# A change to a kernel

A Trainium2 kernel in raw Bass. Each change is traced through the code before it is run; then its result is given, and at the end why.

## The inputs

From the reference program:

~~~python
kernel_name = 'mk_vit_tower_d1_tok_img1024_r4_f1b3a9'
~~~

The reference program's inputs, by name, type and shape:

~~~text
x: float32 [32, 3, 96, 96]
L0_tok_W: float32 [256, 768]
L0_tok_b: float32 [256]
L0_tok_class_token: float32 [1, 1, 256]
L0_tok_pos_embedding: float32 [1, 37, 256]
L0_attn_ln1_w: float32 [256]
L0_attn_ln1_b: float32 [256]
L0_attn_q_w: float32 [256, 256]
L0_attn_q_b: float32 [256]
L0_attn_k_w: float32 [256, 256]
L0_attn_k_b: float32 [256]
L0_attn_v_w: float32 [256, 256]
L0_attn_v_b: float32 [256]
L0_attn_o_w: float32 [256, 256]
L0_attn_o_b: float32 [256]
L0_attn_ln2_w: float32 [256]
L0_attn_ln2_b: float32 [256]
L0_attn_fc_w: float32 [1024, 256]
L0_attn_fc_b: float32 [1024]
L0_attn_proj_w: float32 [256, 1024]
L0_attn_proj_b: float32 [256]
L0_ffn_gate_w: float32 [16, 256]
L0_ffn_Wg: float32 [16, 1024, 256]
L0_ffn_Wu: float32 [16, 1024, 256]
L0_ffn_Wd: float32 [16, 256, 1024]
L0_ffn_Sg: float32 [512, 256]
L0_ffn_Su: float32 [512, 256]
L0_ffn_Sd: float32 [256, 512]
~~~

## The kernel

This version passes the check below. Parts that the changes do not touch are left out, as marked.

~~~python
from contextlib import ExitStack
import numpy as np
import concourse.bass as bass
from concourse import mybir
P = 128
IMAGES, GRID, PATCH_K = 32, 36, 768
SEQ = GRID + 1
T = IMAGES * SEQ
TILES = -(-T // P)
TP = TILES * P
D = 256
KC = D // P
TKC = PATCH_K // P
H, HD = 16, 16
HH = H // 2
MLP = 1024
MC = MLP // P
E = 16
C = int(T * 2.0 / E)
HC = C // 2
SH = 512
SC = SH // P
ROW = D + E
BASE = SEQ + 2
BITS = 30
NOWHERE = 4096.0
PAIRS = MC // 2
WGU = 2 * KC * MLP
WEX = WGU + MC * D
EPS = 1e-5
COL_LN1W, COL_LN1B, COL_LN2W, COL_LN2B, COL_FCB = 0, 2, 4, 6, 8
COLS = 16
B_QKV, B_O, B_PROJ, BIASES = 0, 3 * D, 4 * D, 5 * D
PARTS = (0, 32, 64)
BP = PARTS[-1] + 1
K_ID, K_TRI = 0, P
K_CHUNK = 2 * P
K_PART = K_CHUNK + TILES * E
K_LIM = K_PART + TILES * E
K_IOTA = K_LIM + TILES * E
KCOLS = K_IOTA + HC
# ... lines 42 to 45 left out
ALU = mybir.AluOpType
ACT = mybir.ActivationFunctionType
AX = mybir.AxisListType.X
class Step:
    def __init__(self, i, c):
        self.i, self.c, self.par = i, c, c % 2
    @property
    def n(self):
        return self.i * 2 + self.c
    @property
    def half(self):
        return self.i + self.c // 2
    def off(self, k):
        return Step(self.i, self.c + k)
    def times(self, per, plus):
        return self.i * (2 * per) + (self.c * per + plus)
def vit_tower(nc, patches, sel, wtok, base, wqkv, bias, wo, wfc, wproj, cols, gate,
              wsh, wsd, wex, consts, out):
    with ExitStack() as ctx:
        def sb(name, shape, dt=F32):
            return ctx.enter_context(nc.sbuf_tensor(name, shape, dt))
        def sem(name):
            return ctx.enter_context(nc.semaphore(name))
        bank = [ctx.enter_context(nc.psum_tensor(f"bank{n}", [P, 512], F32)) for n in range(8)]
        ps_tok, ps_tr, ps_qk, ps_v, ps_o = bank[0], bank[1], bank[2], bank[3], bank[4]
        ps_fc, ps_proj = (bank[5], bank[6]), bank[7]
        ps_num = bank[0][:, D:D + HH * HD]
        ps_xn, ps_y = bank[3][:, D:2 * D], bank[7][:, D:2 * D]
        ps_logit, ps_count, ps_prefix, ps_slot = bank[0], bank[1], bank[0], bank[1][:, E:5 * E]
        ps_shared = (bank[2], bank[3], bank[5], bank[6])
        ps_sd = [bank[b][:, h * D:(h + 1) * D] for b in (4, 7, 5, 6) for h in range(2)]
        ps_gate, ps_up, ps_down = (bank[2], bank[5]), (bank[3], bank[6]), (bank[4], bank[7])
        ps_xt, ps_ot = bank[0], bank[1]
        rows = nc.dram_tensor("token_rows", (TP, ROW), F32).ap()
        kst = sb("kst", [P, KCOLS])
        ident = kst[:, K_ID:K_ID + P]
        colc = sb("colc", [P, COLS])
        nhalf = sb("nhalf", [P, 1])
        tri_b = sb("tri_b", [P, P], BF16)
        ones_b = sb("ones_b", [P, P], BF16)
        wtok_s = sb("wtok_s", [P, TKC, D])
        base_s = sb("base_s", [BASE, D])
        wqkv_s = sb("wqkv_s", [P, KC, 3 * D])
        bias_s = sb("bias_s", [BP, BIASES], BF16)
        wo_s = sb("wo_s", [P, KC, D])
        wfc_s = sb("wfc_s", [P, KC, MLP])
        wproj_s = sb("wproj_s", [P, MC, D])
        gate_s = sb("gate_s", [P, KC, E])
        wsh_s = sb("wsh_s", [P, KC, 2 * SH])
        wsd_s = sb("wsd_s", [P, SC, D])
        wex_s = [sb(f"wex_s{b}", [P, WEX]) for b in range(2)]
        patch_s = [sb(f"patch_s{b}", [P, TKC, P]) for b in range(2)]
        sel_s = [sb(f"sel_s{b}", [BASE, P]) for b in range(2)]
        h_all = sb("h_all", [P, TILES, D])
        x_all = sb("x_all", [P, TILES, D])
        hx = sb("hx", [P, D])
        stats = sb("stats", [P, 3, 6])
        mv = sb("mv", [P, 3, 2])
        tmp = sb("tmp", [P, 6])
        rstd = sb("rstd", [P, 4])
        xh = [sb(f"xh{b}", [P, D]) for b in range(2)]
        x2 = [sb(f"x2{b}", [P, D]) for b in range(2)]
        y_s = [sb(f"y_s{b}", [P, D]) for b in range(2)]
        xnT = sb("xnT", [P, KC, P])
        x2T = sb("x2T", [P, KC, P])
        attnT = sb("attnT", [P, KC, P])
        hidT = sb("hidT", [P, MC, P])
        neg = sb("neg", [P, 2 * D])
        expo = sb("expo", [P, 2 * D])
        qk = [sb(f"qk{b}", [P, 2 * D]) for b in range(2)]
        vx = [sb(f"vx{b}", [P, HD, H]) for b in range(2)]
        scratch = sb("scratch", [P, SC * TP])
        prod = [scratch[:, g * HH * D:(g + 1) * HH * D] for g in range(2)]
        raw, rest = (scratch[0:BP, x * BIASES:(x + 1) * BIASES] for x in range(2))
        qkt = sb("qkt", [P, H, H])
        num = sb("num", [P, HH, HD])
        den = sb("den", [P, H])
        rden = sb("rden", [P, H])
        attn = sb("attn", [P, D])
        yT = sb("yT", [P, KC, TP])
        mx = sb("mx", [P, TILES])
        score = sb("score", [P, TILES, E])
        sums = sb("sums", [P, TILES])
        cand = sb("cand", [P, E], I32)
        flip = sb("flip", [P, E], I32)
        cmp = sb("cmp", [P, TILES, E], BF16)
        ge = sb("ge", [P, TILES, 2, E], BF16)
        gef = sb("gef", [P, 2, TILES, E])
        pos = sb("pos", [P, TILES, E])
        pos2 = sb("pos2", [P, TILES, E])
        cgt = sb("cgt", [P, E])
        onehot = [sb(f"onehot{b}", [P, TILES, 2, HC], BF16) for b in range(2)]
        digits = sb("digits", [P, TILES, E, 4], BF16)
        slotf = sb("slotf", [HC, E, 4])
        warm = sb("warm", [1, 1])
        slot = sb("slot", [HC, E, 2], U32)
        gel_sh = sb("gel_sh", [P, 512])
        hshT = scratch[:].rearrange("p (m t) -> p m t", m=SC)
        o_init = [sb(f"o_init{b}", [P, D]) for b in range(2)]
        slot_g = [sb(f"slot_g{b}_{k}", [HC, 1], U32) for b in range(2) for k in range(2)]
        slot_s = [sb(f"slot_s{b}_{k}", [HC, 1], U32) for b in range(2) for k in range(2)]
        weight = [sb(f"weight{b}_{k}", [HC, 1]) for b in range(2) for k in range(2)]
        xg = [sb(f"xg{b}_{k}", [HC, ROW]) for b in range(2) for k in range(2)]
        taken = 0
        def part(n):
            nonlocal taken
            taken += n
            assert taken <= SC * TP
            return scratch[:, taken - n:taken]
        xgT = [part(KC * C).rearrange("p (k c) -> p k c", k=KC) for _ in range(2)]
        gel = [part(2 * C) for _ in range(2)]
        hexT = part(MC * C).rearrange("p (m c) -> p m c", m=MC)
        eoT = part(KC * C).rearrange("p (k c) -> p k c", k=KC)
        eo = [part(D)[0:HC] for _ in range(4)]
        w_in = {n: sem(f"in_{n}") for n in ("bias", "consts", "tok", "qkv", "o", "fc", "proj", "moe")}
        patch_in = [sem(f"patch_in{b}") for b in range(2)]
        gu_in = [sem(f"gu_in{b}") for b in range(2)]
        dn_in = [sem(f"dn_in{b}") for b in range(2)]
        y_out = [sem(f"y_out{b}") for b in range(2)]
        score_out = sem("score_out")
        init_out = [sem(f"init_out{b}") for b in range(2)]
        ones_made, casts_made, bias_made = sem("ones_made"), sem("casts_made"), sem("bias_made")
        tok_done, h_copied = sem("tok_done"), sem("h_copied")
        a_stats, a_rstd, x0_made, xh_made = sem("a_stats"), sem("a_rstd"), sem("x0_made"), sem("xh_made")
        xh_turned, xnT_made = sem("xh_turned"), sem("xnT_made")
        qk_done, v_done, neg_made, exp_made, v_made = sem("qk_done"), sem("v_done"), sem("neg_made"), sem("exp_made"), sem("v_made")
        qk_made, attn_made = sem("qk_made"), sem("attn_made")
        prod_made, num_done = sem("prod_made"), sem("num_done")
        attn_turned, attnT_made, o_done = sem("attn_turned"), sem("attnT_made"), sem("o_done")
        x1_made, c_stats, c_rstd, x2_made = sem("x1_made"), sem("c_stats"), sem("c_rstd"), sem("x2_made")
        x2_turned, x2T_made = sem("x2_turned"), sem("x2T_made")
        fc_done, hid_made = sem("fc_done"), sem("hid_made")
        proj_done, hx_made, h2_made = sem("proj_done"), sem("hx_made"), sem("h2_made")
        f_stats, f_rstd, y_made = sem("f_stats"), sem("f_rstd"), sem("y_made")
        y_turned, yT_made = sem("y_turned"), sem("yT_made")
        v_passed, p_passed = sem("v_passed"), sem("p_passed")
        v_chain, p_chain = sem("v_chain"), sem("p_chain")
        logits_done, centred, exps_made, scores_made = sem("logits_done"), sem("centred"), sem("exps_made"), sem("scores_made")
        cmp_made, counted = sem("cmp_made"), sem("counted")
        split_made, prefixed = sem("split_made"), sem("prefixed")
        digits_made, hot_made, slots_done, slots_made = sem("digits_made"), sem("hot_made"), sem("slots_done"), sem("slots_made")
        sgu_done, sgel_made, shid_made = sem("sgu_done"), sem("sgel_made"), sem("shid_made")
        sd_done, init_made = sem("sd_done"), sem("init_made")
        slot_copied = sem("slot_copied")
        row_in = [sem(f"row_in{b}") for b in range(2)]
        x_turned, xgT_made = sem("x_turned"), sem("xgT_made")
        egu_done, egel_made, ehid_made = sem("egu_done"), sem("egel_made"), sem("ehid_made")
        down_done, eoT_made, e_turned, eo_made = sem("down_done"), sem("eoT_made"), sem("e_turned"), sem("eo_made")
        scattered, weight_made = sem("scattered"), sem("weight_made")
        block = ctx.enter_context(nc.Block())
        SPAN = 2 * P
        SHARED = [(lo, m) for lo in range(0, TP, SPAN) for m in range(SC)]
        EARLY = 3
        FILL = [4 * (len(SHARED) - EARLY) * r // BITS for r in range(BITS + 1)]
        HIDE = {r: [j for j in range(EARLY, len(SHARED))
                    if min(q for q in range(BITS) if FILL[q + 1] >= 4 * (j - EARLY + 1)) + 2 == r]
                for r in range(BITS + 2)}
        @block.sync
        def _(sp):
            def load_patch(s):
                sp.dma_start(patch_s[s.par][:], patches[s.n]).then_inc(patch_in[s.par], 16)
                sp.dma_start(sel_s[s.par][:], sel[s.n]).then_inc(patch_in[s.par], 16)
            load_patch(Step(0, 0))
            sp.dma_start(wtok_s[:], wtok).then_inc(w_in["tok"], 16)
            sp.dma_start(base_s[:], base).then_inc(w_in["tok"], 16)
            load_patch(Step(0, 1))
            sp.dma_start(wo_s[:], wo).then_inc(w_in["o"], 16)
            sp.dma_start(wfc_s[:], wfc).then_inc(w_in["fc"], 16)
            sp.dma_start(wproj_s[:], wproj).then_inc(w_in["proj"], 16)
            def load_gu(s, e):
                sp.dma_start(wex_s[s.par][:, 0:WGU], wex[e, :, 0:WGU]).then_inc(gu_in[s.par], 16)
            def load_dn(s, e):
                sp.dma_start(wex_s[s.par][:, WGU:WEX], wex[e, :, WGU:WEX]).then_inc(dn_in[s.par], 16)
            def store_y(s):
                sp.wait_ge(y_made, s.times(1, 1))
                sp.dma_start(rows[bass.ds(s.n * P, P), 0:D], y_s[s.par][:]).then_inc(y_out[s.par], 16)
            def next_patch(s):
                sp.wait_ge(tok_done, s.times(1, -1))
                load_patch(s)
# ... lines 225 to 253 left out
        def _(gp):
            gp.memset(bias_s[:], 0.0)
            gp.memset(nhalf[:], -0.5)
            gp.memset(ones_b[:], 1.0)
            gp.memset(warm[:], 0.0).then_inc(ones_made, 1)
            gp.wait_ge(ones_made, 1)
            def inverse_root(k, var, base_count):
                gp.sem_inc(p_passed, 1)
                gp.tensor_scalar(tmp[:, k:k + 1], var, EPS, None, ALU.add).then_inc(p_chain, 1)
                gp.wait_ge(p_chain, base_count(1))
                return gp.tensor_tensor(rstd[:, k:k + 1], tmp[:, k:k + 1], nhalf[:], ALU.pow)
            def norm_c(s, at):
                gp.wait_ge(c_stats, s.times(1, 1))
                inverse_root(1, mv[:, 1, 1:2], at).then_inc(c_rstd, 1)
            def norm_a(s, at):
                gp.wait_ge(a_stats, s.times(1, 1))
                gp.wait_ge(xh_made, s.times(1, 0))
                inverse_root(0, mv[:, 0, 1:2], at).then_inc(p_chain, 1)
                gp.wait_ge(p_chain, at(2))
                gp.tensor_tensor(tmp[:, 4:5], rstd[:, 0:1], rstd[:, 0:1], ALU.mult).then_inc(p_chain, 1)
                gp.wait_ge(p_chain, at(3))
                gp.tensor_tensor(tmp[:, 5:6], tmp[:, 4:5], mv[:, 0, 1:2], ALU.mult).then_inc(p_chain, 1)
                gp.wait_ge(p_chain, at(4))
                inverse_root(3, tmp[:, 5:6], lambda k: at(4 + k)).then_inc(a_rstd, 1)
            def norm_f(s, at):
                gp.wait_ge(f_stats, s.times(1, 1))
                inverse_root(2, mv[:, 2, 1:2], at).then_inc(f_rstd, 1)
            def sum_hx(s):
                gp.wait_ge(x1_made, s.times(1, 1))
                gp.wait_ge(h2_made, s.times(1, 0))
                gp.tensor_tensor(hx[:], h_all[:, s.n, :], x_all[:, s.n, :], ALU.add).then_inc(hx_made, 1)
            for t in range(3):
                norm_a(Step(0, t), lambda k, t=t: 5 * t + k)
            def turn(s):
                at = lambda k: s.times(7, 8 + k)
                norm_c(s.off(-1), at)
                sum_hx(s.off(-1))
                norm_a(s.off(2), lambda k: at(1 + k))
                norm_f(s.off(-1), lambda k: at(6 + k))
            with gp.Fori(0, 3) as i:
                turn(Step(i, 1))
                turn(Step(i, 2))
            turn(Step(0, 7))
            count = 8 + 7 * 8
            for c in (TILES - 2, TILES - 1, TILES):
                s = Step(0, c - 1)
                norm_c(s, lambda k: count + k)
                sum_hx(s)
                norm_f(s, lambda k: count + 1 + k)
                count += 2
            def gather(s, first):
                gp.wait_ge(slot_copied, s.times(2, 2))
                if not first:
                    gp.wait_ge(x_turned, s.times(1, -1))
                    gp.wait_ge(weight_made, s.times(2, -2))
                for k in range(2):
                    b = 2 * s.par + k
                    gp.sem_inc(p_passed, 1)
                    gp.indirect_dma_start(xg[b][:], None, rows, bass.IndirectOffsetOnAxis(slot_g[b][:], 0))\
                      .then_inc(row_in[s.par], 16)
            def scatter(s):
                gp.wait_ge(eo_made, s.times(2, 2))
                for k in range(2):
                    b = 2 * s.par + k
                    if k or not (isinstance(s.n, int) and s.n == 0):
                        gp.wait_ge(scattered, s.times(32, 16 * k))
                    gp.sem_inc(p_passed, 1)
                    gp.indirect_dma_start(out, bass.IndirectOffsetOnAxis(slot_s[b][:], 0), eo[b], None,
                                          compute_op=ALU.add).then_inc(scattered, 16)
            for b in range(2):
                gp.wait_ge(y_out[b], 16 * TILES // 2)
            gp.wait_ge(score_out, 16)
            gather(Step(0, 0), True)
            gather(Step(0, 1), True)
            for b in range(2):
                gp.wait_ge(init_out[b], 16 * TILES // 2)
            with gp.Fori(0, E // 2 - 1) as i:
                for u in (1, 2):
                    gather(Step(i, u + 1), False)
                    scatter(Step(i, u - 1))
            scatter(Step(0, E - 2))
            scatter(Step(0, E - 1))
            gp.wait_ge(scattered, 32 * E)
        @block.scalar
        def _(act):
            for q in PARTS:
                act.dma_start(raw[q:q + 1, :], bias).then_inc(w_in["bias"], 16)
            act.dma_start(kst[:], consts).then_inc(w_in["consts"], 16)
            act.dma_start(colc[:], cols).then_inc(w_in["consts"], 16)
            act.dma_start(wqkv_s[:], wqkv).then_inc(w_in["qkv"], 16)
            def copy_h(s):
                act.wait_ge(tok_done, s.times(1, 1))
                act.activation(h_all[:, s.n, :], ps_tok[:, 0:D], ACT.Copy).then_inc(h_copied, 1)
            def scale_xh(s):
                act.wait_ge(x0_made, s.times(1, 1))
                act.activation(xh[s.par][:], x_all[:, s.n, :], ACT.Copy, scale=rstd[:, 3:4]).then_inc(xh_made, 1)
            def affine(dst, src, w, b):
                for k in range(KC):
                    last = act.activation(dst[:, k, :], src[:, k * P:(k + 1) * P], ACT.Identity,
                                          scale=colc[:, w + k:w + k + 1], bias=colc[:, b + k:b + k + 1])
                return last
            def turn_xn(s):
                act.wait_ge(xh_turned, s.times(1, 1))
                affine(xnT, ps_xn, COL_LN1W, COL_LN1B).then_inc(xnT_made, 1)
            def parts_qk(s):
                act.wait_ge(qk_done, s.times(1, 1))
                act.wait_ge(qk_made, s.times(1, 0))
                act.activation(neg[:], ps_qk[:], ACT.Relu, scale=-1.0).then_inc(neg_made, 1)
                act.wait_ge(neg_made, s.times(1, 1))
                act.activation(expo[:], neg[:], ACT.Exp, scale=-1.0).then_inc(exp_made, 1)
            def copy_v(s):
                act.wait_ge(v_done, s.times(1, 1))
                act.activation(vx[s.par][:].rearrange("p e h -> p (e h)"), ps_v[:, 0:D], ACT.Copy).then_inc(v_made, 1)
            def turn_attn(s):
                act.wait_ge(attn_turned, s.times(1, 1))
                act.activation(attnT[:].rearrange("p k t -> p (k t)"), ps_tr[:, 0:D], ACT.Copy).then_inc(attnT_made, 1)
            def turn_x2(s):
                act.wait_ge(x2_turned, s.times(1, 1))
                affine(x2T, ps_tr, COL_LN2W, COL_LN2B).then_inc(x2T_made, 1)
            def gelu(s):
                for g in range(2):
                    act.wait_ge(fc_done, s.times(2, g + 1))
                    for k in range(4):
                        m = 4 * g + k
                        last = act.activation(hidT[:, m, :], ps_fc[g][:, k * P:(k + 1) * P], ACT.Gelu,
                                              bias=colc[:, COL_FCB + m:COL_FCB + m + 1])
                    last.then_inc(hid_made, 1)
            def turn_y(s):
                act.wait_ge(y_turned, s.times(1, 1))
                act.activation(yT[:, :, bass.ds(s.n * P, P)], ps_y.rearrange("p (k t) -> p k t", k=KC),
                               ACT.Copy).then_inc(yT_made, 1)
            act.wait_ge(w_in["consts"], 32)
            copy_h(Step(0, 0))
            scale_xh(Step(0, 0))
            copy_h(Step(0, 1))
            turn_xn(Step(0, 0))
            parts_qk(Step(0, 0))
            copy_v(Step(0, 0))
            scale_xh(Step(0, 1))
            def turn(s, prev, nxt, third):
                if nxt:
                    turn_xn(s.off(1))
                if prev:
                    turn_attn(s.off(-1))
                if nxt:
                    parts_qk(s.off(1))
                    copy_v(s.off(1))
                if prev:
                    turn_x2(s.off(-1))
                if third:
                    copy_h(s.off(2))
                if prev:
                    gelu(s.off(-1))
                if third:
                    scale_xh(s.off(2))
                if prev:
                    turn_y(s.off(-1))
            def gelu_shared(j):
                act.wait_ge(sgu_done, j + 1)
                if j >= 2:
                    act.wait_ge(shid_made, j - 1)
                act.activation(gel_sh[:, (j % 2) * SPAN:(j % 2 + 1) * SPAN], ps_shared[j % 4][:, 0:SPAN],
                               ACT.Gelu).then_inc(sgel_made, 1)
            turn(Step(0, 0), False, True, True)
            with act.Fori(0, 3) as i:
                turn(Step(i, 1), True, True, True)
                turn(Step(i, 2), True, True, True)
            turn(Step(0, 7), True, True, True)
            turn(Step(0, 8), True, True, False)
            turn(Step(0, 9), True, False, False)
            s9 = Step(0, TILES - 1)
            turn_attn(s9)
            gelu_shared(0)
            gelu_shared(1)
            turn_x2(s9)
            gelu(s9)
            gelu_shared(2)
            act.activation(warm[:], warm[:], ACT.Exp)
            turn_y(s9)
            act.wait_ge(centred, 1)
            act.activation(score[:], score[:], ACT.Exp).then_inc(exps_made, 1)
            for j in range(EARLY, len(SHARED)):
                gelu_shared(j)
            def turn_x(s):
                act.wait_ge(x_turned, s.times(1, 1))
                act.activation(xgT[s.par].rearrange("p k c -> p (k c)"), ps_xt[:, 0:KC * C],
                               ACT.Copy).then_inc(xgT_made, 1)
            def gelu_e(s, p):
                act.wait_ge(egu_done, s.times(PAIRS, p + 1))
                act.activation(gel[p % 2], ps_gate[p % 2][:, 0:2 * C], ACT.Gelu).then_inc(egel_made, 1)
            def copy_eoT(s):
                act.wait_ge(down_done, s.times(1, 1))
                for k in range(KC):
                    last = act.activation(eoT[:, k, :], ps_down[k][:, 0:C], ACT.Copy)
                last.then_inc(eoT_made, 1)
            def expert(s, first, last):
                gelu_e(s, 0)
                if not first:
                    copy_eoT(s.off(-1))
                gelu_e(s, 1)
                gelu_e(s, 2)
                if not last:
                    turn_x(s.off(1))
                gelu_e(s, 3)
            turn_x(Step(0, 0))
            expert(Step(0, 0), True, False)
            with act.Fori(0, E // 2 - 1) as i:
                expert(Step(i, 1), False, False)
                expert(Step(i, 2), False, False)
            expert(Step(0, E - 1), False, True)
            copy_eoT(Step(0, E - 1))
        @block.vector
        def _(ve):
            ve.wait_ge(w_in["bias"], 16 * len(PARTS))
            ve.wait_ge(ones_made, 1)
            step = 0
            for n, q in enumerate(PARTS):
                for k in range(n + 1):
                    src = raw if k == 0 else rest
                    ve.tensor_copy(bias_s[q:q + 1, :], src[q:q + 1, :]).then_inc(bias_made, 1)
                    step += 1
                    if k < n:
                        ve.wait_ge(bias_made, step)
                        ve.tensor_tensor(rest[q:q + 1, :], src[q:q + 1, :], bias_s[q:q + 1, :], ALU.subtract).then_inc(bias_made, 1)
                        step += 1
                        ve.wait_ge(bias_made, step)
            ve.wait_ge(w_in["consts"], 32)
            ve.tensor_copy(tri_b[:], kst[:, K_TRI:K_TRI + P]).then_inc(casts_made, 1)
            def moments(k, src, at, done):
                ve.sem_inc(v_passed, 1)
                ve.bn_stats(stats[:, k, :], src).then_inc(v_chain, 1)
                ve.wait_ge(v_chain, at(1))
                ve.sem_inc(v_passed, 1)
                ve.bn_aggr(mv[:, k, :], stats[:, k, :]).then_inc(done, 1)
            def heads(ap, g):
                return ap.rearrange("p (h d) -> p h d", d=HD)[:, g * HH:(g + 1) * HH]
            def qk_product(s, g):
                q = heads(qk[s.par][:, 0:D], g).unsqueeze(2).to_broadcast([P, HH, H, HD])
                k = qk[s.par][:, D:2 * D].rearrange("p (j d) -> p j d", d=HD).unsqueeze(1).to_broadcast([P, HH, H, HD])
                ve.tensor_tensor(prod[g].rearrange("p (h j d) -> p h j d", h=HH, j=H), q, k, ALU.mult).then_inc(v_chain, 1)
            def qk_sum(s, g, at):
                ve.wait_ge(v_chain, at)
                ve.tensor_reduce(qkt[:, g * HH:(g + 1) * HH, :], prod[g].rearrange("p (h j d) -> p h j d", h=HH, j=H),
                                 AX, ALU.add).then_inc(v_chain, 1)
            def v_product_pe(s, at):
                ve.wait_ge(v_made, s.times(1, 1))
                ve.wait_ge(v_chain, at)
                a = qkt[:, HH:, :].rearrange("p h j -> p j h").unsqueeze(3).to_broadcast([P, H, HH, HD])
                v = vx[s.par][:].rearrange("p e j -> p j e").unsqueeze(2).to_broadcast([P, H, HH, HD])
                ve.tensor_tensor(prod[1].rearrange("p (j h e) -> p j h e", j=H, h=HH), a, v, ALU.mult).then_inc(prod_made, 1)
            def v_product(s, at):
                ve.wait_ge(v_chain, at)
                a = qkt[:, 0:HH, :].unsqueeze(2).to_broadcast([P, HH, HD, H])
                v = vx[s.par][:].unsqueeze(1).to_broadcast([P, HH, HD, H])
                ve.tensor_tensor(prod[0].rearrange("p (h e j) -> p h e j", h=HH, e=HD), a, v, ALU.mult).then_inc(v_chain, 1)
            def v_sum(s, at):
                ve.wait_ge(v_chain, at)
                ve.tensor_reduce(num[:], prod[0].rearrange("p (h e j) -> p h e j", h=HH, e=HD), AX, ALU.add).then_inc(v_chain, 1)
            def divide(s, g, src):
                return ve.tensor_tensor(heads(attn[:], g), src, rden[:, g * HH:(g + 1) * HH].unsqueeze(2).to_broadcast([P, HH, HD]),
                                        ALU.mult)
            def a_moments(s, at):
                ve.wait_ge(h_copied, s.times(1, 1))
                moments(0, h_all[:, s.n, :], at, a_stats)
            def a_scale(s):
                ve.wait_ge(a_rstd, s.times(1, 1))
                ve.wait_ge(a_stats, s.times(1, 1))
                ve.tensor_scalar(x_all[:, s.n, :], h_all[:, s.n, :], mv[:, 0, 0:1], rstd[:, 0:1],
                                 ALU.subtract, ALU.mult).then_inc(x0_made, 1)
            def c_moments(s, at):
                ve.wait_ge(o_done, s.times(1, 1))
                ve.tensor_tensor(x_all[:, s.n, :], ps_o[:, 0:D], x_all[:, s.n, :], ALU.add).then_inc(x1_made, 1)
                ve.wait_ge(x1_made, s.times(1, 1))
                moments(1, x_all[:, s.n, :], at, c_stats)
            def c_scale(s):
                ve.wait_ge(c_rstd, s.times(1, 1))
                ve.wait_ge(c_stats, s.times(1, 1))
                ve.tensor_scalar(x2[s.par][:], x_all[:, s.n, :], mv[:, 1, 0:1], rstd[:, 1:2],
                                 ALU.subtract, ALU.mult).then_inc(x2_made, 1)
            def f_moments(s, at):
                ve.wait_ge(proj_done, s.times(1, 1))
                ve.wait_ge(hx_made, s.times(1, 1))
                ve.tensor_tensor(h_all[:, s.n, :], ps_proj[:, 0:D], hx[:], ALU.add).then_inc(h2_made, 1)
                ve.wait_ge(h2_made, s.times(1, 1))
                moments(2, h_all[:, s.n, :], at, f_stats)
            def f_scale(s, has_older):
                ve.wait_ge(f_rstd, s.times(1, 1))
                ve.wait_ge(f_stats, s.times(1, 1))
                if has_older:
                    ve.wait_ge(y_out[s.par], s.half * 16)
                ve.tensor_scalar(y_s[s.par][:], h_all[:, s.n, :], mv[:, 2, 0:1], rstd[:, 2:3],
                                 ALU.subtract, ALU.mult).then_inc(y_made, 1)
            def combine(s):
                ve.wait_ge(exp_made, s.times(1, 1))
                ve.scalar_tensor_tensor(qk[s.par][:], ps_qk[:], 0.0, expo[:], ALU.max, ALU.add).then_inc(qk_made, 1)
# ... lines 549 to 553 left out
            CHAIN = 11
            def turn(s, at, prev, nxt, third):
                n = 0
                def gain():
                    nonlocal n
                    n += 1
                    return at(n)
                ve.wait_ge(qk_made, s.times(1, 1))
                qk_product(s, 1)
                product1 = gain()
                qk_product(s, 0)
                product0 = gain()
                if prev:
                    c_moments(s.off(-1), lambda k, n=n: at(n + k))
                    gain()
                qk_sum(s, 1, product1)
                sum1 = gain()
                if prev:
                    c_scale(s.off(-1))
                qk_sum(s, 0, product0)
                sum0 = gain()
                v_product_pe(s, sum1)
                if third:
                    a_moments(s.off(2), lambda k, n=n: at(n + k))
                    gain()
                ve.wait_ge(v_chain, sum0)
                ve.tensor_reduce(den[:], qkt[:], AX, ALU.add).then_inc(v_chain, 1)
                summed = gain()
                if nxt:
                    combine(s.off(1))
                if third:
                    a_scale(s.off(2))
                v_product(s, sum0)
                product0 = gain()
                ve.wait_ge(v_chain, summed)
                ve.reciprocal(rden[:], den[:]).then_inc(v_chain, 1)
                gain()
                v_sum(s, product0)
                done = gain()
                if prev:
                    f_moments(s.off(-1), lambda k, n=n: at(n + k))
                    gain()
                ve.wait_ge(v_chain, done)
                divide(s, 0, num[:])
                if prev:
                    f_scale(s.off(-1), not isinstance(s.n, int) or s.n >= 3)
                ve.wait_ge(num_done, s.times(1, 1))
                divide(s, 1, ps_num.rearrange("p (h e) -> p h e", e=HD)).then_inc(attn_made, 1)
                return n
            chain = 2
            chain += turn(Step(0, 0), lambda k: 2 + k, False, True, True)
            assert chain == CHAIN
            at = lambda s: lambda k: s.times(CHAIN, k)
            for c in (1, 2):
                turn(Step(0, c), at(Step(0, c)), True, True, True)
            with ve.Fori(0, 2) as i:
                for c in (3, 4):
                    turn(Step(i, c), at(Step(i, c)), True, True, True)
            turn(Step(0, 7), at(Step(0, 7)), True, True, True)
            chain = CHAIN * 8
            chain += turn(Step(0, 8), lambda k: CHAIN * 8 + k, True, True, False)
            chain += turn(Step(0, 9), lambda k, c=chain: c + k, True, False, False)
            def shared_hidden(j):
                lo, m = SHARED[j]
                ve.wait_ge(sgel_made, j + 1)
                ve.tensor_tensor(hshT[:, m, lo:lo + SPAN], ps_shared[j % 4][:, SPAN:2 * SPAN],
                                 gel_sh[:, (j % 2) * SPAN:(j % 2 + 1) * SPAN], ALU.mult).then_inc(shid_made, 1)
# ... lines 621 to 629 left out
            def link(ins):
                nonlocal chain
                chain += 1
                ins.then_inc(v_chain, 1)
                ve.wait_ge(v_chain, chain)
# ... lines 635 to 646 left out
            def shared_out(t):
                ve.wait_ge(sd_done, (t | 1) + 1)
                if t >= 2:
                    ve.wait_ge(init_out[t % 2], 16 * (t // 2))
                ve.tensor_tensor(o_init[t % 2][:], ps_sd[t % 8], h_all[:, t, :], ALU.add).then_inc(init_made, 1)
# ... lines 652 to 688 left out
            def hot(q):
                if q >= 2:
                    ve.wait_ge(slots_done, q - 1)
                a = pos[:, :, 2 * q:2 * q + 2].unsqueeze(3).to_broadcast([P, TILES, 2, HC])
                ve.tensor_tensor(onehot[q % 2][:], a, iota, ALU.is_equal).then_inc(hot_made, 1)
            def tokens(q):
                ve.wait_ge(slots_done, q + 1)
                f = slotf[:, 2 * q:2 * q + 2, :]
                ve.tensor_copy(f.rearrange("p e k -> p (e k)"), ps_slot[0:HC, 8 * q:8 * q + 8]).then_inc(slots_made, 1)
                ve.wait_ge(slots_made, q + 1)
                link(ve.scalar_tensor_tensor(slot[:, 2 * q:2 * q + 2, :], f[:, :, 0:2], float(P), f[:, :, 2:4], ALU.mult, ALU.add))
            def copy_slot(s):
                for k in range(2):
                    ve.tensor_copy(slot_g[2 * s.par + k][:], slot[:, s.n, k:k + 1]).then_inc(slot_copied, 1)
# ... lines 703 to 712 left out
            def hidden(s, p):
                ve.wait_ge(egel_made, s.times(PAIRS, p + 1))
                ve.tensor_tensor(hexT[:, 2 * p:2 * p + 2, :].rearrange("p m c -> p (m c)"),
                                 ps_up[p % 2][:, 0:2 * C], gel[p % 2], ALU.mult).then_inc(ehid_made, 1)
            def take_weight(s):
                if not (isinstance(s.n, int) and s.n < 2):
                    ve.wait_ge(eo_made, s.times(2, -2))
                ve.wait_ge(row_in[s.par], s.half * 32 + 32)
                for k in range(2):
                    ve.tensor_copy(weight[2 * s.par + k][:], xg[2 * s.par + k][:, bass.ds(s.n + D, 1)]).then_inc(weight_made, 1)
            def weigh(s):
                if not (isinstance(s.n, int) and s.n < 2):
                    ve.wait_ge(scattered, s.times(32, -32))
                for k in range(2):
                    ve.tensor_copy(slot_s[2 * s.par + k][:], slot[:, s.n, k:k + 1])
                ve.wait_ge(e_turned, s.times(1, 1))
                ve.wait_ge(weight_made, s.times(2, 2))
                for k in range(2):
                    ve.tensor_scalar(eo[2 * s.par + k], ps_ot[0:HC, k * D:(k + 1) * D],
                                     weight[2 * s.par + k][:], None, ALU.mult).then_inc(eo_made, 1)
# ... lines 733 to 765 left out
        def _(pe):
            def turn_two(dst, src, done):
                for k in range(KC):
                    last = pe.transpose(dst[:, k * P:(k + 1) * P], src[:, k * P:(k + 1) * P], ident)
                last.then_inc(done, 1)
            def add_bias(dst, lo, n):
                pe.matmul(dst[:, 0:n], ones_b[0:BP, :], bias_s[:, lo:lo + n], start=True, stop=False)
            def embed(s, part=None):
                cut = TKC // 2
                if part != 1:
                    pe.wait_ge(patch_in[s.par], s.half * 32 + 32)
                    if not (isinstance(s.n, int) and s.n == 0):
                        pe.wait_ge(h_copied, s.times(1, 0))
                    pe.matmul(ps_tok[:, 0:D], sel_s[s.par][:], base_s[:], start=True, stop=False)
                for k in range(cut if part == 1 else 0, cut if part == 0 else TKC):
                    last = pe.matmul(ps_tok[:, 0:D], patch_s[s.par][:, k, :], wtok_s[:, k, :], start=False, stop=(k == TKC - 1))
                if part != 0:
                    last.then_inc(tok_done, 1)
            def turn_xh(s):
                pe.wait_ge(xh_made, s.times(1, 1))
                if not (isinstance(s.n, int) and s.n == 0):
                    pe.wait_ge(v_made, s.times(1, 0))
                turn_two(ps_xn, xh[s.par], xh_turned)
            def project_qk(s):
                pe.wait_ge(xnT_made, s.times(1, 1))
                if not (isinstance(s.n, int) and s.n == 0):
                    pe.wait_ge(qk_made, s.times(1, 0))
                add_bias(ps_qk, B_QKV, 2 * D)
                for k in range(KC):
                    last = pe.matmul(ps_qk[:], xnT[:, k, :], wqkv_s[:, k, 0:2 * D], start=False, stop=(k == KC - 1))
                last.then_inc(qk_done, 1)
            def project_v(s):
                add_bias(ps_v, B_QKV + 2 * D, D)
                for k in range(KC):
                    last = pe.matmul(ps_v[:, 0:D], xnT[:, k, :], wqkv_s[:, k, 2 * D:3 * D], start=False, stop=(k == KC - 1))
                last.then_inc(v_done, 1)
            def turn_attn(s):
                pe.wait_ge(attn_made, s.times(1, 1))
                turn_two(ps_tr, attn, attn_turned)
            def project_attn(s):
                pe.wait_ge(attnT_made, s.times(1, 1))
                if not (isinstance(s.n, int) and s.n == 0):
                    pe.wait_ge(x1_made, s.times(1, 0))
                add_bias(ps_o, B_O, D)
                for k in range(KC):
                    last = pe.matmul(ps_o[:, 0:D], attnT[:, k, :], wo_s[:, k, :], start=False, stop=(k == KC - 1))
                last.then_inc(o_done, 1)
            def turn_x2(s):
                pe.wait_ge(x2_made, s.times(1, 1))
                turn_two(ps_tr, x2[s.par], x2_turned)
            def mlp(s):
                pe.wait_ge(x2T_made, s.times(1, 1))
                for m in range(MC):
                    for k in range(KC):
                        last = pe.matmul(ps_fc[m // 4][:, (m % 4) * P:(m % 4 + 1) * P], wfc_s[:, k, m * P:(m + 1) * P],
                                         x2T[:, k, :], start=(k == 0), stop=(k == KC - 1))
                    if m % 4 == 3:
                        last.then_inc(fc_done, 1)
            def project_mlp(s):
                if not (isinstance(s.n, int) and s.n == 0):
                    pe.wait_ge(h2_made, s.times(1, 0))
                    pe.wait_ge(yT_made, s.times(1, 0))
                add_bias(ps_proj, B_PROJ, D)
                for m in range(MC):
                    if m % 4 == 0:
                        pe.wait_ge(hid_made, s.times(2, m // 4 + 1))
                    last = pe.matmul(ps_proj[:, 0:D], hidT[:, m, :], wproj_s[:, m, :], start=False, stop=(m == MC - 1))
                last.then_inc(proj_done, 1)
            def turn_y(s):
                pe.wait_ge(y_made, s.times(1, 1))
                turn_two(ps_y, y_s[s.par], y_turned)
            def sum_values(s):
                pe.wait_ge(prod_made, s.times(1, 1))
                pe.wait_ge(h_copied, TILES if isinstance(s.n, int) and s.n > TILES - 3 else s.times(1, 3))
                n = HH * HD
                for j in range(H):
                    last = pe.matmul(ps_num, ident, prod[1][:, j * n:(j + 1) * n], start=(j == 0), stop=(j == H - 1))
                last.then_inc(num_done, 1)
            pe.wait_ge(w_in["tok"], 32)
            embed(Step(0, 0))
            embed(Step(0, 1))
            pe.wait_ge(w_in["consts"], 32)
            turn_xh(Step(0, 0))
            pe.wait_ge(bias_made, 9)
            pe.wait_ge(w_in["qkv"], 16)
            project_qk(Step(0, 0))
            project_v(Step(0, 0))
            def turn(s, prev, nxt, third):
                if nxt:
                    turn_xh(s.off(1))
                if prev:
                    turn_attn(s.off(-1))
                if nxt:
                    project_qk(s.off(1))
                if prev:
                    project_attn(s.off(-1))
                if nxt:
                    project_v(s.off(1))
                if third:
                    embed(s.off(2), 0)
                if prev:
                    turn_x2(s.off(-1))
                if third:
                    embed(s.off(2), 1)
                if prev:
                    mlp(s.off(-1))
                    project_mlp(s.off(-1))
                sum_values(s)
                if prev:
                    turn_y(s.off(-1))
            turn(Step(0, 0), False, True, True)
            pe.wait_ge(w_in["o"], 16)
            pe.wait_ge(w_in["fc"], 16)
            pe.wait_ge(w_in["proj"], 16)
            with pe.Fori(0, 3) as i:
                turn(Step(i, 1), True, True, True)
                turn(Step(i, 2), True, True, True)
            turn(Step(0, 7), True, True, True)
            turn(Step(0, 8), True, True, False)
            turn(Step(0, 9), True, False, False)
            def shared_gate_up(j):
                lo, m = SHARED[j]
                if j >= 4:
                    pe.wait_ge(shid_made, j - 3)
                for x in range(2):
                    for k in range(KC):
                        last = pe.matmul(ps_shared[j % 4][:, x * SPAN:(x + 1) * SPAN],
                                         wsh_s[:, k, x * SH + m * P:x * SH + (m + 1) * P], yT[:, k, lo:lo + SPAN],
                                         start=(k == 0), stop=(k == KC - 1))
                        if x == 1 and k == KC - 1:
                            last.then_inc(sgu_done, 1)
                        yield
            def logits(t):
                for k in range(KC):
                    last = pe.matmul(ps_logit[:, t * E:(t + 1) * E], yT[:, k, t * P:(t + 1) * P], gate_s[:, k, :],
                                     start=(k == 0), stop=(k == KC - 1))
                return last
            s9 = Step(0, TILES - 1)
            turn_attn(s9)
            project_attn(s9)
            pe.wait_ge(w_in["moe"], 48)
            for j in range(2):
                for _ in shared_gate_up(j):
                    pass
            turn_x2(s9)
            mlp(s9)
            project_mlp(s9)
            for _ in shared_gate_up(2):
                pass
            for t in range(TILES - 1):
                logits(t)
            turn_y(s9)
            pe.wait_ge(yT_made, TILES)
            logits(TILES - 1).then_inc(logits_done, 1)
            def shared_down(t):
                if t >= 8:
                    pe.wait_ge(init_made, 2)
                for m in range(SC):
                    last = pe.matmul(ps_sd[t % 8], hshT[:, m, t * P:(t + 1) * P], wsd_s[:, m, :],
                                     start=(m == 0), stop=(m == SC - 1))
                last.then_inc(sd_done, 1)
            filler = (step for j in range(EARLY, len(SHARED)) for step in shared_gate_up(j))
            for r in range(BITS):
                pe.wait_ge(cmp_made, r + 1)
                for t in range(TILES):
                    last = pe.matmul(ps_count[:, 0:E], ones_b[:], cmp[:, t, :], start=(t == 0), stop=(t == TILES - 1))
                last.then_inc(counted, 1)
                for _ in range(FILL[r + 1] - FILL[r]):
                    next(filler)
            pe.wait_ge(split_made, 2)
            pe.wait_ge(casts_made, 1)
            n = 2 * E
            g = ge[:].rearrange("p t k e -> p (t k e)")
            pe.matmul(ps_prefix[:, 0:TILES * n], tri_b[:], g, start=True, stop=False)
            for t in range(TILES - 1):
                left = TILES - 1 - t
                pe.matmul(ps_prefix[:, (t + 1) * n:TILES * n].rearrange("p (t c) -> p t c", c=n), ones_b[:],
                          g[:, t * n:(t + 1) * n].unsqueeze(1).to_broadcast([P, left, n]),
                          start=False, stop=(t == TILES - 2))
            for t in range(TILES):
                last = pe.matmul(ps_count[:, 0:E], ones_b[:], ge[:, t, 0, :], start=(t == 0), stop=(t == TILES - 1))
            last.then_inc(prefixed, 1)
            def slots(q):
                pe.wait_ge(hot_made, q + 1)
                if q:
                    pe.wait_ge(slots_made, q)
                for e in (2 * q, 2 * q + 1):
                    for t in range(TILES):
                        last = pe.matmul(ps_slot[0:HC, 4 * e:4 * e + 4], onehot[q % 2][:, t, e % 2, :], digits[:, t, e, :],
                                         start=(t == 0), stop=(t == TILES - 1))
                last.then_inc(slots_done, 1)
            pe.wait_ge(shid_made, len(SHARED))
            for t in range(4):
                shared_down(t)
            pe.wait_ge(digits_made, 1)
            slots(0)
            shared_down(4)
            slots(1)
            for t in range(5, TILES):
                shared_down(t)
            def turn_x(s):
                pe.wait_ge(row_in[s.par], s.half * 32 + 32)
                for b in range(2):
                    for k in range(KC):
                        last = pe.transpose(ps_xt[:, k * C + b * HC:k * C + (b + 1) * HC],
                                            xg[2 * s.par + b][:, k * P:(k + 1) * P], ident[0:HC, 0:HC])
                last.then_inc(x_turned, 1)
            def gate_up(s, p):
                if p == 0:
                    pe.wait_ge(gu_in[s.par], s.half * 16 + 16)
                    pe.wait_ge(xgT_made, s.times(1, 1))
                if not (isinstance(s.n, int) and s.n == 0 and p < 2):
                    pe.wait_ge(ehid_made, s.times(PAIRS, p - 1))
                for w, dst in ((0, ps_gate), (KC * MLP, ps_up)):
                    for x in range(2):
                        m = 2 * p + x
# ... lines 982 to 986 left out
            def down(s, p):
                if p == 0:
                    pe.wait_ge(dn_in[s.par], s.half * 16 + 16)
                pe.wait_ge(ehid_made, s.times(PAIRS, p + 1))
                for m in (2 * p, 2 * p + 1):
                    for k in range(KC):
                        lo = WGU + m * D + k * P
                        last = pe.matmul(ps_down[k][:, 0:C], wex_s[s.par][:, lo:lo + P], hexT[:, m, :],
                                         start=(m == 0), stop=(m == MC - 1))
                if p == PAIRS - 1:
                    last.then_inc(down_done, 1)
            def turn_eo(s):
                pe.wait_ge(eoT_made, s.times(1, 1))
                if not (isinstance(s.n, int) and s.n == 0):
                    pe.wait_ge(eo_made, s.times(2, 0))
                pe.wait_ge(slots_made, E // 2)
                for b in range(2):
                    for k in range(KC):
                        last = pe.transpose(ps_ot[0:HC, b * D + k * P:b * D + (k + 1) * P], eoT[:, k, b * HC:(b + 1) * HC], ident)
                last.then_inc(e_turned, 1)
# ... lines 1007 to 1037 left out
    def chunks(w):
        return np.ascontiguousarray(w.T.reshape(-1, P, w.shape[0]).transpose(1, 0, 2))
# ... lines 1040 to 1064 left out
    def expert_chunks(w):
        e, o, k = w.shape
        return w.transpose(0, 2, 1).reshape(e, k // P, P, o).transpose(0, 2, 1, 3).reshape(e, P, -1)
# ... lines 1068 to 1078 left out
_ORDER = ["patches", "sel", "wtok", "base", "wqkv", "bias", "wo", "wfc", "wproj", "cols", "gate",
          "wsh", "wsd", "wex", "consts"]
def kernel(**inputs):
    import concourse.bacc as _bacc
    from concourse.bass_utils import run_bass_kernel_spmd as _run
    laid = _lay_out(inputs)
    nc = _bacc.Bacc("TRN2", target_bir_lowering=False, num_devices=1)
    args = [nc.dram_tensor(f"in_{n}", laid[n].shape, mybir.dt.from_np(laid[n].dtype), kind="ExternalInput").ap()
            for n in _ORDER]
    args.append(nc.dram_tensor("out_rows", (TP, D), F32, kind="ExternalOutput").ap())
    vit_tower(nc, *args)
    r = _run(nc, [{f"in_{n}": laid[n] for n in _ORDER}], core_ids=[0])
    return r.results[0]["out_rows"][:T].reshape(IMAGES, SEQ, D)
~~~

## The check

Each version is built for the chip and then run in the instruction-level simulator with its race detector on. The run must end, and the outputs must be finite and agree with the reference within bounds. A version can fail by a data race, a semaphore race, a deadlock, NaN or inf, wrong values, a read of memory that it has not written, or a refusal by the build. The simulator fills memory that was never written with NaN and refuses most reads of bytes that still belong to an earlier tile.

## Change 1, to the kernel above

~~~diff
--- before.py
+++ after.py
@@ -137,7 +137,7 @@
         onehot = [sb(f"onehot{b}", [P, TILES, 2, HC], BF16) for b in range(2)]
         digits = sb("digits", [P, TILES, E, 4], BF16)
         slotf = sb("slotf", [HC, E, 4])
-        warm = sb("warm", [1, 1])
+        warm = sb("warm", [1, 2])
         slot = sb("slot", [HC, E, 2], U32)
         gel_sh = sb("gel_sh", [P, 512])
         hshT = scratch[:].rearrange("p (m t) -> p m t", m=SC)
@@ -355,10 +355,11 @@
             def turn_xn(s):
                 act.wait_ge(xh_turned, s.times(1, 1))
                 affine(xnT, ps_xn, COL_LN1W, COL_LN1B).then_inc(xnT_made, 1)
-            def parts_qk(s):
+            def negate_qk(s):
                 act.wait_ge(qk_done, s.times(1, 1))
                 act.wait_ge(qk_made, s.times(1, 0))
                 act.activation(neg[:], ps_qk[:], ACT.Relu, scale=-1.0).then_inc(neg_made, 1)
+            def exp_qk(s):
                 act.wait_ge(neg_made, s.times(1, 1))
                 act.activation(expo[:], neg[:], ACT.Exp, scale=-1.0).then_inc(exp_made, 1)
             def copy_v(s):
@@ -387,16 +388,23 @@
             scale_xh(Step(0, 0))
             copy_h(Step(0, 1))
             turn_xn(Step(0, 0))
-            parts_qk(Step(0, 0))
+            negate_qk(Step(0, 0))
+            exp_qk(Step(0, 0))
             copy_v(Step(0, 0))
             scale_xh(Step(0, 1))
-            def turn(s, prev, nxt, third):
+            turn_xn(Step(0, 1))
+            def load_exp():
+                act.activation(warm[:, 1:2], warm[:, 0:1], ACT.Exp)
+            def turn(s, older, prev, nxt, third):
                 if nxt:
-                    turn_xn(s.off(1))
+                    load_exp()
+                    negate_qk(s.off(1))
                 if prev:
                     turn_attn(s.off(-1))
+                if older:
+                    turn_y(s.off(-2))
                 if nxt:
-                    parts_qk(s.off(1))
+                    exp_qk(s.off(1))
                     copy_v(s.off(1))
                 if prev:
                     turn_x2(s.off(-1))
@@ -406,29 +414,29 @@
                     gelu(s.off(-1))
                 if third:
                     scale_xh(s.off(2))
-                if prev:
-                    turn_y(s.off(-1))
+                    turn_xn(s.off(2))
             def gelu_shared(j):
                 act.wait_ge(sgu_done, j + 1)
                 if j >= 2:
                     act.wait_ge(shid_made, j - 1)
                 act.activation(gel_sh[:, (j % 2) * SPAN:(j % 2 + 1) * SPAN], ps_shared[j % 4][:, 0:SPAN],
                                ACT.Gelu).then_inc(sgel_made, 1)
-            turn(Step(0, 0), False, True, True)
+            turn(Step(0, 0), False, False, True, True)
+            turn(Step(0, 1), False, True, True, True)
             with act.Fori(0, 3) as i:
-                turn(Step(i, 1), True, True, True)
-                turn(Step(i, 2), True, True, True)
-            turn(Step(0, 7), True, True, True)
-            turn(Step(0, 8), True, True, False)
-            turn(Step(0, 9), True, False, False)
+                turn(Step(i, 2), True, True, True, True)
+                turn(Step(i, 3), True, True, True, True)
+            turn(Step(0, 8), True, True, True, False)
+            turn(Step(0, 9), True, True, False, False)
             s9 = Step(0, TILES - 1)
             turn_attn(s9)
+            turn_y(Step(0, TILES - 2))
             gelu_shared(0)
             gelu_shared(1)
             turn_x2(s9)
             gelu(s9)
             gelu_shared(2)
-            act.activation(warm[:], warm[:], ACT.Exp)
+            load_exp()
             turn_y(s9)
             act.wait_ge(centred, 1)
             act.activation(score[:], score[:], ACT.Exp).then_inc(exps_made, 1)
@@ -850,17 +858,18 @@
             pe.wait_ge(w_in["qkv"], 16)
             project_qk(Step(0, 0))
             project_v(Step(0, 0))
-            def turn(s, prev, nxt, third):
-                if nxt:
-                    turn_xh(s.off(1))
-                if prev:
-                    turn_attn(s.off(-1))
+            turn_xh(Step(0, 1))
+            def turn(s, older, prev, nxt, third):
                 if nxt:
                     project_qk(s.off(1))
                 if prev:
-                    project_attn(s.off(-1))
+                    turn_attn(s.off(-1))
+                if older:
+                    turn_y(s.off(-2))
                 if nxt:
                     project_v(s.off(1))
+                if prev:
+                    project_attn(s.off(-1))
                 if third:
                     embed(s.off(2), 0)
                 if prev:
@@ -870,19 +879,19 @@
                 if prev:
                     mlp(s.off(-1))
                     project_mlp(s.off(-1))
+                if third:
+                    turn_xh(s.off(2))
                 sum_values(s)
-                if prev:
-                    turn_y(s.off(-1))
-            turn(Step(0, 0), False, True, True)
+            turn(Step(0, 0), False, False, True, True)
             pe.wait_ge(w_in["o"], 16)
             pe.wait_ge(w_in["fc"], 16)
             pe.wait_ge(w_in["proj"], 16)
+            turn(Step(0, 1), False, True, True, True)
             with pe.Fori(0, 3) as i:
-                turn(Step(i, 1), True, True, True)
-                turn(Step(i, 2), True, True, True)
-            turn(Step(0, 7), True, True, True)
-            turn(Step(0, 8), True, True, False)
-            turn(Step(0, 9), True, False, False)
+                turn(Step(i, 2), True, True, True, True)
+                turn(Step(i, 3), True, True, True, True)
+            turn(Step(0, 8), True, True, True, False)
+            turn(Step(0, 9), True, True, False, False)
             def shared_gate_up(j):
                 lo, m = SHARED[j]
                 if j >= 4:
@@ -902,6 +911,7 @@
                 return last
             s9 = Step(0, TILES - 1)
             turn_attn(s9)
+            turn_y(Step(0, TILES - 2))
             project_attn(s9)
             pe.wait_ge(w_in["moe"], 48)
             for j in range(2):
~~~

### Trace

1. Hunks in order.
- `warm` grows from [1,1] to [1,2].
- ACT: `parts_qk` is split into `negate_qk` (bank2 to `neg`) and `exp_qk` (`neg` to `expo`).
- ACT preamble: `turn_xn(Step(0, 1))` is added, along with `load_exp` on `warm`. In the body `turn_y` becomes s-2 and moves early (bank7, `yT`), and `turn_xn` becomes s+2 at the end (bank3, `xnT`).
- ACT trips: peeled 0 and 1, loop 2..7, then 8 and 9. The tail gains `turn_y(8)`.
- PE: `turn_xh(1)` joins the preamble. The body order is project_qk(s+1), turn_attn(s-1), turn_y(s-2), project_v(s+1), project_attn(s-1), embed(s+2), turn_x2, mlp and project_mlp(s-1), turn_xh(s+2), sum_values(s). The same peeling applies, and the tail gains `turn_y(8)`.

2. Coverage. TILES = 10. The loop covers n = 2i+2 and 2i+3 for i = 0..2, that is 2..7.
- turn_y: turns 2..9 give 0..7, then 8 and `s9`; ten on both engines.
- turn_xh and turn_xn: 0 and 1 in the preamble, 2..9 in turns 0..7.
- project_qk and negate_qk: 0, then 1..9 in turns 0..8.
- sum_values runs 0..9. At n = 7 the wait is `s.times(1, 3)` = 10, and at 8 and 9 the constant is TILES = 10.
All counts match, and parity follows c.

3. Space. The printed tensors sum to about 205,976 bytes per partition, against roughly 208 KiB = 212,992. The growth is 4 bytes, so about 7,000 remain before padding; small tensors' padding is far below that.

4. Does `load_exp` in turn 0 read `warm[:, 0:1]` before it is written? `gp.memset(warm[:], 0.0).then_inc(ones_made, 1)` covers both columns, and gp waits for it before norm_a(0). From there a_rstd leads to a_scale(0), x0_made, and ACT's `scale_xh(Step(0, 0))`, which precedes turn 0. The read is ordered. Repeated writes of `warm[:, 1:2]` come from one engine. The Trainium skill (PSUM page) describes the ScalarE queue as strict FIFO, and each `exp_qk` waits on neg_made, raised by the activation issued after `load_exp`. The next trip's write therefore follows a confirmed completion. The operands are one-partition fp32 SBUF, with start offsets that are multiples of 4.

5. Bank3 and `xnT`. PE turn_xh(s+2) writes `ps_xn`. Could ACT still be in copy_v(s+1)? `pe.wait_ge(v_made, s.times(1, 0))` with n = s+2 demands s+2 increments, that is copies 0..s+1. Could turn_xn(s+2) overwrite `xnT` under project_v(s+1)? It waits `xh_turned` ≥ s+3, raised by a PE instruction after project_v(s+1), and the skill's tensor engine page has matmuls completing in program order. Next turn's project_v(s+2) writes bank3 after project_qk(s+2), which waited `xnT_made` ≥ s+3, so ACT's read has ended. For the preamble: turn_xh(1) waits xh_made 2 and v_made 1, which ACT supplies through copy_v(0) and scale_xh(1) before its own turn_xn(1).

6. Bank7, with the removed late turn_y. PE turn_y(s-2) waits y_made ≥ s-1, raised by f_scale(s-2) after f_moments(s-2) read `ps_proj`. project_mlp(s-1) waits `yT_made` ≥ s-1, that is turn_y 0..s-2, so ACT's read ends before PE rewrites the bank. f_moments(s-1) on DVE waits proj_done(s-1), so ACT and DVE reads do not meet either. Its start flag clears bits over the bank, but the transposed values are already consumed. Tail: project_mlp(9) waits 9, met by turn_y(0..8) with 8 now before it.

7. `y_s` reuse. f_scale(s) overwrites what turn_y(s-2) reads, and its `y_out` wait covers only the store. f_moments(s), however, waited proj_done(s), produced in PE turn s+1 after turn_y(s-2) in turn s. For s = 9, proj_done(9) follows turn_y(7) and turn_y(8).

8. `neg`, `expo`, bank2. negate_qk(s+1) waits qk_made ≥ s+1, so combine(s) has read `expo` and bank2, and exp_qk(s) has read `neg`. With turn_attn and turn_y between the halves, `exp_qk` still waits neg_made ≥ s+2. combine(s+1) waits exp_made. project_qk carries the same qk_made wait.

9. `vx`, `attn`, banks 0, 1, 4.
- project_v(s+1) now precedes project_attn(s-1). Does copy_v(s+1) overwrite `vx` under v_product(s-1)? turn_attn(s-1), with `attn_made` ≥ s, still precedes project_v(s+1), and attn_made follows the v_sum chain wait; num_done covers the PE product.
- embed(s+2) in bank0 also lies after turn_attn(s-1), hence after divide read `ps_num`.
- sum_values waits h_copied ≥ s+3.
- `ps_tr`: turn_x2(s-1) follows project_attn's attnT_made wait; turn_attn(s-1) follows mlp(s-2)'s x2T_made wait.
- project_attn waits x1_made ≥ s-1 for bank4.
- `xh[par]`: scale_xh(s+2) follows ACT's turn_xn(s), which waited xh_turned.

10. Deadlock, middle turn s = 4. PE project_qk(5) needs xnT_made 6, from the end of ACT turn 3, and qk_made 5, from DVE turn 3. turn_attn(3) and turn_y(2) need DVE turn 3. project_attn(3) feeds c_moments(3), then c_scale(3), turn_x2, mlp and gelu. turn_xh(6) stands before sum_values(4): does it need anything behind num_done(4)? It needs scale_xh(6), then a_scale(6), which DVE turn 4 issues before `ve.wait_ge(num_done, ...)`. a_scale(6) needs gp norm_a(6): a_stats 7, xh_made 6, and earlier x1_made 4 and h2_made 3, all available. combine(5), ahead of a_scale(6), needs exp_qk(5), which waits only for turn_attn(3) and turn_y(2). ACT's turn_xn(6) waits for PE after project_mlp(3), whose gelu(3) came earlier. No cycle.

11. Turn 0 has no older or prev work: project_qk(1) needs xnT_made 2; turn_xh(2) needs v_made 2 from copy_v(1); then sum_values(0). Turn 1 uses `wo_s`, `wfc_s` and `wproj_s` only after the three waits placed before it.

12. Tail. ACT: turn_attn(9), turn_y(8), gelu_shared(0) and (1). PE: turn_attn(9), turn_y(8), project_attn(9), gate-up 0 and 1. The orders match. y_made 9 comes from DVE turn 9 before attn_made 10. logits(0..8) follow project_mlp(9), which holds yT_made ≥ 9.

13. Left out: SP's turn order, DVE's preamble, `_lay_out` and parts of `expert` and `gate_up`. DVE and SP are untouched, and the order in which PE and ACT meet their preamble signals is the old one.

14. Forecast: no fault met. The riskiest new access is turn_xh(s+2) writing bank3 within the same turn as copy_v(s+1), closed by `pe.wait_ge(v_made, s.times(1, 0))`; next is the late turn_y in bank7, closed by `pe.wait_ge(yT_made, s.times(1, 0))`. The version should pass.

Verdict before the run: it passes the check (chance of passing: 91 in 100).

### Result

The version passed the check.

## Why change 1 passed

A near version produced NaN or inf:

~~~text
NonfiniteError: dt.float32@warm_set:[[1, 1], [1, 1]]_acted has 1 nonfinite elements, 100%
~~~

From that version to this one:

~~~diff
--- before.py
+++ after.py
@@ -138,5 +138,5 @@
         digits = sb("digits", [P, TILES, E, 4], BF16)
         slotf = sb("slotf", [HC, E, 4])
-        warm = sb("warm", [1, 1])
+        warm = sb("warm", [1, 2])
         slot = sb("slot", [HC, E, 2], U32)
         gel_sh = sb("gel_sh", [P, 512])
@@ -395,5 +395,5 @@
             turn_xn(Step(0, 1))
             def load_exp():
-                act.activation(warm[:], warm[:], ACT.Exp)
+                act.activation(warm[:, 1:2], warm[:, 0:1], ACT.Exp)
             def turn(s, older, prev, nxt, third):
                 if nxt:
~~~

The change turns one `Exp` on `warm` into ten calls: `load_exp()` runs in turns 0 to 8, where `nxt` is true, and once in the tail. The weakest point is the value that each call reads.

In `act.activation(warm[:, 1:2], warm[:, 0:1], ACT.Exp)` the source column keeps the 0.0 from `gp.memset(warm[:], 0.0)`, and no printed line writes column 0 afterwards. Every call therefore yields about 1.

The near version had `act.activation(warm[:], warm[:], ACT.Exp)` on a [1, 1] tensor, so each result fed the next call: 0, 1, 2.718, about 15.15, about 3.8e6, then overflow at the fifth call, in turn 4. The message names `warm_set`, a [1, 1] access with one nonfinite element, 100%. The call number is computed, not printed. The starting kernel used the same in-place form safely because it ran once.

The rule comes from the code and the message: the check rejects a nonfinite result of an activation even in a tensor that feeds no output.

The moved turns also hold. `pe.wait_ge(v_made, s.times(1, 0))` guards bank3 before `turn_xh(s.off(2))`, and `pe.wait_ge(yT_made, s.times(1, 0))` guards bank7 against `project_mlp`. Removing those waits: not run.

On a chip. No chip run of this version is shown, and a pass in the simulator leaves that open.

The trace in hindsight. The forecast was right. Steps 5 to 10 decided it by closing the bank, buffer and deadlock risks of the reordered turns. The real numerical risk was only half seen: step 4 followed who first writes `warm[:, 0:1]` and the order of repeated writes to `warm[:, 1:2]`, but never asked what ten calls do to the value, and step 14 ranked bank3 and bank7 as riskiest.

Recounted: 205,976 bytes before the change and 205,980 after it, about 7,000 left, ten `turn_y` and ten `turn_xh`, `s.times(1, 3)` = 10 at 7, `xnT_made` 6 for `project_qk(5)`.

Step 13 names some of the left-out lines; step 3 leaves the builder's padding unseen. The pass settles the build's space and, for the simulator only, the absence of a deadlock.

To carry over. When a dummy activation that ran once is moved into a repeated turn, iterate its value over all the calls. If its output is also its input, check that the recurrence stays finite, even when nothing uses the result.
